# A change to a kernel

A Trainium2 kernel in raw Bass. Each change is traced through the code before it is run; then its result is given, and at the end why.

## The inputs

The reference program's inputs, by name, type and shape:

~~~text
x: float32 [64, 64, 256]
ctx_512: float32 [64, 64, 64]
L0_attn_Wq: float32 [16, 256, 16]
L0_attn_bq: float32 [16, 16]
L0_attn_Wk: float32 [4, 256, 16]
L0_attn_bk: float32 [4, 16]
L0_attn_Wv: float32 [4, 256, 16]
L0_attn_bv: float32 [4, 16]
L0_xattn_Wc: float32 [256, 256]
L0_xattn_bc: float32 [256]
L0_ffn_gate_weight: float32 [64, 256]
L0_ffn_Wg: float32 [64, 176, 256]
L0_ffn_Wu: float32 [64, 176, 256]
L0_ffn_Wd: float32 [64, 256, 176]
L0_ffn_Sg: float32 [352, 256]
L0_ffn_Su: float32 [352, 256]
L0_ffn_Sd: float32 [256, 352]
~~~

## The kernel

This version passes the check below. Parts that the changes do not touch are left out, as marked.

~~~python
import concourse.bass as bass
from concourse import mybir
from contextlib import ExitStack
F32 = mybir.dt.float32
BF16 = mybir.dt.bfloat16
I32 = mybir.dt.int32
U32 = mybir.dt.uint32
ALU = mybir.AluOpType
ACT = mybir.ActivationFunctionType
AX = mybir.AxisListType
B, S, E = 64, 64, 256
H, G, D = 16, 4, 16
NT = B * S // 128
GT = 4
NG = NT // GT
GB = 2 * GT
TOK = 128 * GT
HH = H // 2
HQ = H // 4
# ... lines 20 to 26 left out
NR = 3
NE, M = 64, 176
MH = M // 2
MS = 352
NGRP, TOPG, TOPK = 8, 3, 6
CAP = 96
EB = 8
# ... lines 34 to 56 left out
class Ring:
    def __init__(self, uses):
        self.uses = uses
        self.at = {name: j for j, (name, _) in enumerate(uses)}
    def bank(self, name):
# ... lines 62 to 64 left out
    def saved(self, name):
        j = self.at[name]
        who = self.uses[j][1]
        return who, sum(w == who for _, w in self.uses[:j + 1])
# ... lines 69 to 94 left out
def ring_uses():
    uses = []
    for m in range(FIRST, LAST):
# ... lines 98 to 114 left out
        elif m % 4 == 2:
# ... lines 116 to 119 left out
        elif m % 4 == 3:
            if 0 <= (m + 5) // 4 < 2 * NG:
                uses.append((("K", (m + 5) // 4), "act"))
            if routed((m - 7) // 4):
                uses += [(("XN0", (m - 7) // 4), "act"), (("XN1", (m - 7) // 4), "act")]
        else:
            if is_self((m + 4) // 4):
                uses.append((("Q0", (m + 4) // 4), "act"))
            if is_cross((m + 4) // 4):
                uses.append((("XT0", (m + 4) // 4), "act"))
# ... lines 130 to 135 stand in the diff
    X, ident, ident_bf, mask, half_pow, zeros = (mem[k] for k in ("X", "ident", "ident_bf", "mask", "half_pow", "zeros"))
    xh, xhT, qT, kT, kbd, vT, vbd, ET, E_, mx, mv, st, rstd, nmr, rc, att, oT = (
        mem[k] for k in ("xh", "xhT", "qT", "kT", "kbd", "vT", "vbd", "ET", "E", "mx", "amv", "ast", "arstd", "nmr",
                         "rc", "att", "oT"))
    Sc, O, banks = mem["Sc"], mem["O"], mem["ring"]
    xnT, gate, desc, pack, logT, lg, m4, r4, sc, gs, gs2, g8, gm, tmp, tmp2, t8, wa, rmv, rst, rrstd, rnmr = (
        mem[k] for k in ("xnT", "gate", "desc", "pack", "logT", "lg", "m4", "r4", "sc", "gs", "gs2", "g8", "gm", "tmp",
                         "tmp2", "t8", "wa", "rmv", "rst", "rrstd", "rnmr"))
    s_in, s_x0, s_x, s_ctx, n_in, n_x = (w[k] for k in ("s_in", "s_x0", "s_x", "s_ctx", "n_in", "n_x"))
# ... lines 145 to 157 left out
    s_sc = sem("scores")
    s_mx = sem("score_max")
    s_sub = sem("score_shift")
# ... lines 161 to 181 left out
    s_sm = sem("softmax_step")
    s_g8 = sem("groups_sorted")
# ... lines 184 to 189 stand in the diff
    s_wa = sem("weights")
    s_wk = sem("weights_t_saved")
    saver = {"act": s_act, "dve": s_dve}
    ring = Ring(ring_uses())
    KDMA = 16 * H
    def bank(name):
        return banks[ring.bank(name)]
    def saved(name):
        who, count = ring.saved(name)
        return saver[who], count
    def emptied(name):
        who, count = ring.emptied(name)
        return saver[who], count
    with nc.Block() as block:
        @block.sync
        def _(sp):
            def block_keys(g):
                if is_self(g):
                    sp.wait_ge(s_k, g + 1)
                else:
                    sp.wait_ge(*saved(("K", g)))
                if g >= 2:
                    sp.wait_ge(s_sc, 4 * (g - 1))
                for c in range(1 if g == 0 else 2):
                    for h in range(HH):
                        src = 16 * (2 * c + h // HQ)
                        sp.dma_start(kbd[g % 2][D * h:D * (h + 1), c, :, h % HQ, :],
                                     kT[src:src + D, :].rearrange("p (b k) -> p b k", k=S)).then_inc(s_kbd, 16)
# ... lines 218 to 243 left out
            for g in range(2 * NG):
# ... lines 245 to 253 left out
                if g == 1:
                    late_inputs()
                    sp.dma_start(w["rows"][NT * 128:, :], zeros[0:CAP, 0:E + NE]).then_inc(s_zd, 16)
# ... lines 257 to 262 stand in the diff
                    store_weights(g - 5)
            for k in range(2):
# ... lines 265 to 268 left out
        def _(pe):
            def empty_bank(name):
                if ring.emptied(name):
                    pe.wait_ge(*emptied(name))
                return bank(name)
# ... lines 274 to 281 left out
            def project(name, weight, g):
                out = empty_bank(name)
                pe.wait_ge(*saved(("XT1", g)))
# ... lines 285 to 302 left out
            def values_t(g):
                out = empty_bank(("VT", g))
                pe.wait_ge(*saved(("K", g)))
# ... lines 306 to 309 left out
            def scores(m):
                g, t = m // GT, m % GT
                cross = is_cross(g)
                if t == 0:
                    pe.wait_ge(s_kbd, KDMA * (g + 1))
                    pe.wait_ge(*saved(("XT1" if cross else "Q1", g)))
                if m >= 2:
                    pe.wait_ge(s_sub, m - 1)
                for c in range(2):
# ... lines 319 to 323 left out
                    for r, b in ((0, 0), (1, 0), (0, 1), (1, 1)):
                        rows = slice(64 * r, 64 * (r + 1))
                        at = 128 * t + 64 * b
# ... lines 327 to 330 left out
                last.then_inc(s_sc, 1)
            def probs_t(m):
                pe.wait_ge(s_exp, m + 1)
                for v in range(2):
                    out = empty_bank((f"TP{v}", m))
                    for j in range(4):
                        at = 512 * v + 128 * j
                        last = nc.tensor.transpose(out[:, 128 * j:128 * (j + 1)], E_[:, m % 2, at:at + 128], ident[:])
                    last.then_inc(s_fill, 1)
            def pv(m):
                g, t = m // GT, m % GT
                if t == 0:
                    if is_cross(g):
                        pe.wait_ge(s_vb, 2 * (g - NG + 1))
                    else:
                        pe.wait_ge(*saved(("VT", g)))
                pe.wait_ge(*saved(("TP1", m)))
# ... lines 348 to 364 left out
            def wc(m):
                out = empty_bank(("WC", m))
                pe.wait_ge(*saved(("OT", m)))
# ... lines 368 to 381 left out
            def logits(g):
                out = empty_bank(("LP", g))
                pe.wait_ge(*saved(("XN1", g)))
                for c in range(2):
                    last = nc.tensor.matmul(out[0:NE, :], gate[:, c, :], xnT[:, c, TOK * (g - NG):TOK * (g - NG + 1)],
                                            start=c == 0, stop=c == 1)
                last.then_inc(s_fill, 1)
            def logits_t(g):
                out = empty_bank(("LT", g))
                pe.wait_ge(*saved(("LP", g)))
# ... lines 392 to 395 left out
            def weights_t(g):
# ... lines 397 to 403 left out
                last.then_inc(s_packed, 1)
                pe.wait_ge(s_wa, g - NG + 1)
# ... lines 406 to 411 stand in the diff
                    pv(m - 1)
                if 0 <= m + 1 < 2 * NT:
# ... lines 414 to 416 left out
                if 0 <= m < 2 * NT:
# ... lines 418 to 431 left out
                elif m % 4 == 2:
# ... lines 433 to 436 left out
                elif m % 4 == 3:
# ... lines 438 to 441 left out
                else:
                    if is_self((m + 4) // 4):
                        queries((m + 4) // 4, 0)
                    if is_cross((m + 4) // 4):
# ... lines 446 to 451 stand in the diff
                act.wait_ge(s_rs, g + 1)
                if g >= 1:
                    act.wait_ge(s_fill, ring.filled((f"XT{t // 2}", g - 1)))
                nc.scalar.activation(xh[:, t, :], X[:, GT * (g % NG) + t, :], ACT.Identity,
                                     bias=nmr[:, g % 2, t:t + 1], scale=rstd[:, g % 2, t:t + 1]).then_inc(s_xh, 1)
            def xt(g, v):
                name = (f"XT{v}", g)
                act.wait_ge(s_fill, ring.filled(name))
                src = bank(name)[:].rearrange("p (t c q) -> p c t q", t=2, c=2)
                cols = slice(256 * v, 256 * (v + 1))
                if is_cross(g):
                    if v == 0:
                        act.wait_ge(s_sc, 4 * (g - 1))
                    nc.scalar.activation(qT[:, g % 2, :, cols].rearrange("p c (t q) -> p c t q", t=2), src,
                                         ACT.Identity, scale=SCALE).then_inc(s_act, 1)
                else:
                    nc.scalar.copy(xhT[:, g % 2, :, cols].rearrange("p c (t q) -> p c t q", t=2), src).then_inc(s_act, 1)
            def keys(g):
                name = ("K", g)
                act.wait_ge(s_fill, ring.filled(name))
# ... lines 472 to 487 left out
            def queries(g, c):
                if c == 0 and g >= 2:
                    act.wait_ge(s_sc, 4 * (g - 1))
                name = (f"Q{c}", g)
                act.wait_ge(s_fill, ring.filled(name))
                nc.scalar.activation(qT[:, g % 2, c, :], bank(name)[:], ACT.Identity,
                                     scale=SCALE, bias=w["bqs_sb"][:, c:c + 1]).then_inc(s_act, 1)
            def values(g):
                name = ("VT", g)
                act.wait_ge(s_fill, ring.filled(name))
# ... lines 498 to 506 left out
            def out_t(m):
                name = ("OT", m)
                act.wait_ge(s_fill, ring.filled(name))
                nc.scalar.copy(oT[:, m % 2].rearrange("p c q -> p (c q)"), bank(name)[:, 0:E]).then_inc(s_act, 1)
            def probs(m):
                if m >= 2:
                    act.wait_ge(s_pv, m - 1)
                for v in range(2):
                    name = (f"TP{v}", m)
                    act.wait_ge(s_fill, ring.filled(name))
                    nc.scalar.copy(ET[:, m % 2, 4 * v:4 * v + 4].rearrange("p j q -> p (j q)"),
                                   bank(name)[:]).then_inc(s_act, 1)
            def route_norm(g):
                act.wait_ge(s_rrs, g - NG + 1)
                if g >= NG + 2:
                    act.wait_ge(s_row[g % 2], 16 * ((g - NG) // 2))
                    act.wait_ge(s_fill, ring.filled(("XN1", g - 2)))
                else:
                    act.wait_ge(s_fill, ring.filled(("Q1", g - 2 if g - 2 < NG else NG - 1)))
# ... lines 526 to 529 left out
            def xn_t(g):
                for c in range(2):
                    name = (f"XN{c}", g)
                    act.wait_ge(s_fill, ring.filled(name))
                    nc.scalar.copy(xnT[:, c, TOK * (g - NG):TOK * (g - NG + 1)], bank(name)[:]).then_inc(s_act, 1)
            def logits(g):
                name = ("LP", g)
                act.wait_ge(s_fill, ring.filled(name))
                if g >= NG + 1:
                    act.wait_ge(s_fill, ring.filled(("LT", g - 1)))
                nc.scalar.copy(logT[:], bank(name)[0:NE, :]).then_inc(s_act, 1)
            def logit_exp(g):
                act.wait_ge(*saved(("LT", g)))
                nc.scalar.activation(lg[:], lg[:], ACT.Exp).then_inc(s_ex, 1)
            def weights_t(g):
                name = ("WP", g)
                act.wait_ge(s_fill, ring.filled(name))
                nc.scalar.copy(mem["wt"][weight_rows(g), half_cols(g)], bank(name)[0:NE, :]).then_inc(s_wk, 1)
            def exp(m):
                act.wait_ge(s_sub, m + 1)
                nc.scalar.activation(E_[:, m % 2, :], E_[:, m % 2, :], ACT.Exp).then_inc(s_exp, 1)
            def first_keys():
                act.wait_ge(s_k, 1)
                for h in range(HH):
# ... lines 554 to 559 stand in the diff
            for m in range(FIRST, LAST):
                if crossed(m - 2):
                    out_t(m - 2)
                if 0 <= m < 2 * NT:
# ... lines 564 to 586 left out
                elif m % 4 == 3:
                    if 0 <= (m + 5) // 4 < 2 * NG:
                        keys((m + 5) // 4)
                if 0 <= m + 1 < 2 * NT:
# ... lines 591 to 598 left out
                elif m % 4 == 2:
                    if is_self((m + 2) // 4):
                        values((m + 2) // 4)
                elif m % 4 == 3:
                    if routed((m - 7) // 4):
                        xn_t((m - 7) // 4)
                else:
                    if is_self((m + 4) // 4):
                        queries((m + 4) // 4, 0)
                    if is_cross((m + 4) // 4):
# ... lines 609 to 614 stand in the diff
                if g == 0 and t == 0:
                    dve.wait_ge(s_x0, 16)
# ... lines 617 to 626 left out
            def shift(m):
                dve.wait_ge(s_sc, m + 1)
                sc = Sc[m % 2][:].rearrange("p r (h k) -> p (r h) k", k=S)
                nc.vector.reduce_max(mx[:, m % 2, :], sc, AX.X).then_inc(s_mx, 1)
                if m >= 2:
                    dve.wait_ge(s_fill, ring.filled(("TP1", m - 2)))
                dve.wait_ge(s_mx, m + 1)
                nc.vector.tensor_tensor(E_[:, m % 2, :].rearrange("p (h k) -> p h k", k=S), sc,
                                        mx[:, m % 2, :].unsqueeze(2).to_broadcast([128, H, S]),
                                        ALU.subtract).then_inc(s_sub, 1)
# ... lines 637 to 640 left out
            def output(m):
                o = O[:, 0:H * VW].rearrange("p (h v) -> p h v", v=VW)
                if crossed(m - 2):
                    dve.wait_ge(s_fill, ring.filled(("OT", m - 2)))
# ... lines 645 to 650 left out
            def wc(m):
                name = ("WC", m)
                dve.wait_ge(s_fill, ring.filled(name))
                if m % GT == 0:
                    dve.wait_ge(s_b, m // GT - NG + 1)
                nc.vector.tensor_tensor(X[:, m - NT, :], bank(name)[:, 0:E], X[:, m - NT, :], ALU.add).then_inc(s_dve, 1)
            def route_stats(m):
                n = m - NT
                dve.wait_ge(s_dve, ring.saved(("WC", m))[1])
# ... lines 660 to 666 left out
            def logits(g):
                i, name = g - NG, ("LT", g)
                dve.wait_ge(s_fill, ring.filled(name))
# ... lines 670 to 697 left out
            def experts(g):
# ... lines 699 to 708 left out
                if i >= 2:
                    dve.wait_ge(s_fill, ring.filled(("WP", g - 2)))
# ... lines 711 to 754 left out
        def _(pool):
# ... lines 756 to 817 left out
            nc.gpsimd.memset(kbd[1][:], 0.0).then_inc(s_clr, 1)
# ... lines 819 to 831 left out
            for m in range(FIRST, LAST):
# ... lines 833 to 845 left out
                    keep((m - 11) // 4)
                if m % 4 == 0 and routed((m - 12) // 4):
# ... lines 848 to 854 stand in the diff
        out += [("U", g, u) for u in range(6)] + [("D", g, t) for t in range(GT)]
    return out
def moe_phase(nc, ctx, mem, w):
    def sem(name):
        return ctx.enter_context(nc.semaphore(f"m_{name}"))
    X, ident, xnT, key, wt, kw, nz, tk, outs, top1, low, left, cand, off, bits, top2, both, thr, top, tokf, slot, mark, lastk, sg, su, hT, sh, tokens, targets = (
        mem[k] for k in ("X", "ident", "xnT", "keys", "wt", "kw", "nz", "tk", "outs", "top1", "low", "left", "cand", "off", "bits", "top2", "both", "thr", "top", "tokf", "slot",
                         "mark", "lastk", "sg", "su", "hT", "sh", "tokens", "targets"))
    xg, xT, sil, hid, wcol, own, lastone, lastrow = (
# ... lines 864 to 888 stand in the diff
    s_sil = sem("silu")
    s_hid = sem("hidden")
# ... lines 891 to 907 left out
    s_list = sem("tokens_ready")
# ... lines 909 to 913 left out
    s_g = [sem(f"gathered{j}") for j in range(EB)]
# ... lines 915 to 923 left out
    s_l = [sem(f"last_stored{j}") for j in range(EB)]
# ... lines 925 to 931 left out
    def late_drained(k):
        kind, g, n = LATE[k]
        i = g - GE
# ... lines 935 to 937 left out
    with nc.Block() as block:
        @block.sync
        def _(sp):
# ... lines 941 to 949 stand in the diff
            for e in range(NE):
                if e + EB < NE:
                    sp.wait_ge(s_gu, e + 1)
                    sp.dma_start(wgu[:, e % EB, :], w["wgu"][e + EB]).then_inc(s_w[e % EB], 16)
                    sp.wait_ge(s_d, e + 1)
                    sp.dma_start(wd[:, e % EB, :], w["wd"][e + EB]).then_inc(s_w[e % EB], 16)
# ... lines 956 to 958 left out
            for j in range(EB):
                sp.wait_ge(s_l[j], 16 * (NE // EB))
            for h in range(2):
                sp.dma_start(lastsb[NE * h:NE * (h + 1), :], w["lasts"]).then_inc(s_last, 16)
# ... lines 963 to 965 left out
            sp.wait_ge(s_add, GE)
            for k in range(2):
                sp.wait_ge(s_s[k], 16 * NE // 2)
            for g in range(NG):
                sp.dma_start(y0[:, g], sums[0][g]).then_inc(s_y[g], 16)
                sp.dma_start(y1[g], sums[1][g]).then_inc(s_y[g], 16)
        @block.tensor
        def _(pe):
            def up(g, u, out):
                c, k = u // 2, u % 2
                m0, m = MC[c]
                for e in range(2):
                    last = nc.tensor.matmul(out[0:m, :], sgu[:, e, k * MS + m0:k * MS + m0 + m],
                                            xnT[:, e, TOK * g:TOK * (g + 1)], start=e == 0, stop=e == 1)
                return last
            def down(t, out):
                for c, (m0, m) in enumerate(MC):
                    last = nc.tensor.matmul(out, hT[0:m, c, 128 * t:128 * (t + 1)], sd[0:m, c, :],
                                            start=c == 0, stop=c == 2)
# ... lines 985 to 992 stand in the diff
                    if g >= 1:
                        pe.wait_ge(s_sh, 2 * (g - 1) + b + 1)
                    pe.wait_ge(s_hid, 3 * (g + 1))
                    down(2 * b, P[6 + b][:, 0:E])
                    down(2 * b + 1, P[6 + b][:, E:2 * E]).then_inc(s_dn, 1)
            def late(k):
                kind, g, n = LATE[k]
                out = P[6 + k % 2]
                if k < 2:
                    pe.wait_ge(s_sh, 2 * (GE - 1) + k + 1)
# ... lines 1003 to 1006 left out
                else:
                    pe.wait_ge(s_lhid, 3 * (g - GE + 1))
                    down(n, out[:, 0:E]).then_inc(s_late, 1)
            def rows_t(e):
                j = e % EB
                pe.wait_ge(s_g[j], 16 * (e // EB + 1))
                if e >= 2:
                    pe.wait_ge(s_xe, e - 1)
                for c in range(2):
                    last = nc.tensor.transpose(XP[e % 2][0:128, CAP * c:CAP * (c + 1)],
                                               xg[:, j, 128 * c:128 * (c + 1)], ident[0:CAP, 0:CAP])
                last.then_inc(s_x, 1)
            def gate_up(e):
                j = e % EB
                pe.wait_ge(s_w[j], 32 * (e // EB + 1))
# ... lines 1022 to 1024 left out
                for u in range(4):
                    for c in range(2):
                        last = nc.tensor.matmul(GP[e % 2][0:MH, CAP * u:CAP * (u + 1)],
                                                wgu[:, j, 4 * MH * c + MH * u:4 * MH * c + MH * (u + 1)],
                                                xT[:, e % 2, c, :], start=c == 0, stop=c == 1)
                last.then_inc(s_gu, 1)
            def expert_down(e):
                j = e % EB
                pe.wait_ge(s_h, e + 1)
                if e >= 2:
                    pe.wait_ge(s_o, e - 1)
                for u in range(2):
# ... lines 1037 to 1048 stand in the diff
            for k in range(AHEAD):
                late(k)
            for e in range(NE + 2):
# ... lines 1052 to 1063 left out
            pe.wait_ge(s_ladd, GT * (NG - GE))
            for b in range(2 * NG):
                if b >= 8:
                    pe.wait_ge(s_xo, b - 7)
                for t in range(2):
                    at = 256 * (b % NG) + 128 * t
                    rows = weight_rows(NG + b // 2)
                    last = nc.tensor.matmul(P[b % 8][:, E * t:E * (t + 1)], wt[rows, at:at + 128], lastsb[rows, :],
                                            start=True, stop=True)
                last.then_inc(s_ov, 1)
        @block.scalar
# ... lines 1075 to 1085 stand in the diff
                    act.wait_ge(s_dn, 2 * g + b + 1)
                    if g >= 1:
                        act.wait_ge(s_add, g)
                    nc.scalar.copy(sh[:, 2 * b:2 * b + 2, :].rearrange("p t e -> p (t e)"), P[6 + b][:]).then_inc(s_sh, 1)
            def late_silu(k):
                kind, g, n = LATE[k]
                if kind == "U" and n % 2 == 0:
                    c, m = n // 2, MC[n // 2][1]
                    act.wait_ge(s_late, k + 1)
                    if g == GE:
                        act.wait_ge(s_hid, 3 * GE)
                    else:
                        act.wait_ge(s_lhid, 3 * (g - GE - 1) + c + 1)
                    nc.scalar.activation(sg[0:m, c, :], P[6 + k % 2][0:m, :], ACT.Silu).then_inc(s_lsil, 1)
            def save(e):
# ... lines 1101 to 1103 left out
                nc.scalar.copy(xT[:, e % 2].rearrange("p c s -> p (c s)"), XP[e % 2][:, 0:2 * CAP]).then_inc(s_xe, 1)
            def silu(e):
# ... lines 1106 to 1108 left out
                nc.scalar.activation(sil[:, e % 2], GP[e % 2][0:MH, 0:2 * CAP], ACT.Silu).then_inc(s_esil, 1)
            gate(0)
            for g in range(1, GE):
                gate(g)
                save_down(g - 1)
            save_down(GE - 1)
            for k in range(AHEAD):
# ... lines 1116 to 1126 left out
            act.wait_ge(s_out, 16 * NG)
        @block.gpsimd
# ... lines 1129 to 1135 stand in the diff
            def add(g):
                pool.wait_ge(s_sh, 2 * (g + 1))
                nc.gpsimd.tensor_tensor(X[:, GT * g:GT * (g + 1), :], X[:, GT * g:GT * (g + 1), :], sh[:],
                                        ALU.add).then_inc(s_add, 1)
            def last_token():
                rows = slice(0, 128)
                pool.wait_ge(s_min, 4)
                pool.wait_ge(s_slot, 2)
                v = lastk[rows, 0:1]
                base, left = lastk[rows, 1:2], lastk[rows, 2:3]
                nc.gpsimd.tensor_scalar(base, v, -(UNIT - 1) / 2, ROUND, ALU.add, ALU.add).then_inc(s_bit, 1)
                pool.wait_ge(s_bit, 1)
                nc.gpsimd.tensor_scalar(base, base, -ROUND, None, ALU.add).then_inc(s_bit, 1)
                pool.wait_ge(s_bit, 2)
                nc.gpsimd.tensor_tensor(left, v, base, ALU.subtract).then_inc(s_bit, 1)
                nc.gpsimd.tensor_scalar(off[rows, :], off[rows, :], base, None, ALU.subtract).then_inc(s_bit, 1)
                for i in range(BT):
                    bit = float(2 ** (BT - 1 - i))
                    pool.wait_ge(s_bit, 4 + 2 * i)
                    nc.gpsimd.tensor_scalar(bits[rows, i:i + 1], left, bit, bit, ALU.is_ge, ALU.mult).then_inc(s_bit, 1)
                    pool.wait_ge(s_bit, 5 + 2 * i)
                    nc.gpsimd.tensor_tensor(left, left, bits[rows, i:i + 1], ALU.subtract).then_inc(s_bit, 1)
                pool.wait_ge(s_bit, 4 + 2 * BT)
                nc.gpsimd.tensor_scalar(bits[rows, :], bits[rows, :], 0.0, None, ALU.is_gt).then_inc(s_bit, 1)
                pool.wait_ge(s_bit, 5 + 2 * BT)
                nc.gpsimd.tensor_tensor(off[rows, :], off[rows, :], bits[rows, :], ALU.mult).then_inc(s_bit, 1)
                pool.wait_ge(s_bit, 6 + 2 * BT)
                nc.gpsimd.tensor_scalar(bits[rows, :], bits[rows, :], 0.0, -NOKEY, ALU.is_equal, ALU.mult).then_inc(s_bit, 1)
                pool.wait_ge(s_bit, 7 + 2 * BT)
                nc.gpsimd.tensor_tensor(off[rows, :], off[rows, :], bits[rows, :], ALU.add).then_inc(s_bit, 1)
            def gather(e):
                j = e % EB
                if e >= EB:
                    pool.wait_ge(s_x, e - EB + 1)
                    pool.wait_ge(s_wc, e - EB + 1)
                pool.indirect_dma_start(xg[:, j, :], None, w["rows"],
                                        bass.IndirectOffsetOnAxis(ap=tokens[:, e:e + 1], axis=0)).then_inc(s_g[j], 16)
            def scatter(e):
# ... lines 1174 to 1176 left out
                pool.indirect_dma_start(w["sums"][e % 2],
                                        bass.IndirectOffsetOnAxis(ap=targets[:, e:e + 1], axis=0),
                                        outs[:, e % EB, :], None, compute_op=ALU.add).then_inc(s_s[e % 2], 16)
            nc.gpsimd.iota(slot[:], pattern=[[UNIT, CAP]], base=0, channel_multiplier=0,
# ... lines 1181 to 1187 left out
            for m, fill in ((own, 0.0), (lastone, 1.0), (lastrow, float(NT * 128 + CAP - 1))):
                nc.gpsimd.affine_select(out=m[:], in_=m[:], compare_op=ALU.not_equal, fill=fill, base=-(CAP - 1),
                                        pattern=[[0, 1]], channel_multiplier=1).then_inc(s_one, 1)
            hidden(0)
            nc.gpsimd.tensor_scalar(nz[:], key[:], 0.0, NOKEY, ALU.is_equal, ALU.mult).then_inc(s_nz, 1)
# ... lines 1193 to 1204 stand in the diff
            pool.wait_ge(s_list, 1)
            for e in range(EB):
                gather(e)
            add(GE - 1)
            pool.wait_ge(s_list, 2)
            for e in range(NE):
                if e >= 3:
                    scatter(e - 3)
                if e + EB < NE:
                    gather(e + EB)
            for e in range(NE - 3, NE):
                scatter(e)
            for g in range(NG):
                pool.wait_ge(s_y[g], 32)
                nc.gpsimd.tensor_tensor(y0[:, g], y0[:, g], y1[g], ALU.add).then_inc(s_sum, 1)
        @block.vector
        def _(dve):
            def late_drain(k):
                kind, g, n = LATE[k]
                out = P[6 + k % 2]
                if kind == "U" and n % 2 == 1:
                    c, m = n // 2, MC[n // 2][1]
                    dve.wait_ge(s_late, k + 1)
                    dve.wait_ge(s_lsil, 3 * (g - GE) + c + 1)
                    nc.vector.tensor_tensor(hT[0:m, c, :], sg[0:m, c, :], out[0:m, :], ALU.mult).then_inc(s_lhid, 1)
# ... lines 1230 to 1233 left out
            def weights(e):
                j = e % EB
                dve.wait_ge(s_g[j], 16 * (e // EB + 1))
                nc.vector.tensor_scalar(wcol[:, j:j + 1], xg[:, j, E + e:E + e + 1], own[:], lastone[:],
                                        ALU.mult, ALU.add).then_inc(s_wc, 1)
            def hidden(e):
# ... lines 1240 to 1242 left out
                nc.vector.tensor_tensor(hid[:, e % 2].rearrange("p u s -> p (u s)"), sil[:, e % 2],
                                        GP[e % 2][0:MH, 2 * CAP:4 * CAP], ALU.mult).then_inc(s_h, 1)
            def weigh(e):
# ... lines 1246 to 1248 left out
                if e >= EB:
                    dve.wait_ge(s_s[e % 2], 16 * ((e - EB) // 2 + 1))
                    dve.wait_ge(s_l[j], 16 * (e // EB))
# ... lines 1252 to 1263 left out
            nc.vector.tensor_reduce(lastk[:, 3:4], nz[:], AX.X, ALU.min).then_inc(s_min, 1)
# ... lines 1265 to 1269 left out
            nc.vector.tensor_copy(lastk[NE:128, 4:5], lastk[0:NE, 3:4]).then_inc(s_min, 1)
            nc.vector.tensor_copy(lastk[0:NE, 4:5], lastk[NE:128, 3:4]).then_inc(s_min, 1)
# ... lines 1272 to 1274 left out
            nc.vector.tensor_tensor(lastk[:, 0:1], lastk[:, 3:4], lastk[:, 4:5], ALU.min).then_inc(s_min, 1)
# ... lines 1276 to 1293 left out
            nc.vector.tensor_copy(both[NE:128, 0:CAP], top2[0:NE, :]).then_inc(s_merge, 1)
            nc.vector.tensor_copy(both[NE:128, CAP:2 * CAP], top2[NE:128, :]).then_inc(s_merge, 1)
# ... lines 1296 to 1303 left out
            dve.wait_ge(s_mcut, CAP // 8)
            nc.vector.tensor_copy(thr[NE:128, :], top[NE:128, CAP - 2:CAP - 1]).then_inc(s_thr, 1)
# ... lines 1306 to 1308 left out
            nc.vector.tensor_reduce(lastk[NE:128, 2:3], off[NE:128, :], AX.X, ALU.max).then_inc(s_tok, 1)
            nc.vector.tensor_scalar(mark[NE:128, :], top[NE:128, :], 0.0, None, ALU.is_equal).then_inc(s_tok, 1)
            dve.wait_ge(s_tok, 1)
            nc.vector.tensor_scalar(lastk[NE:128, 5:6], lastk[NE:128, 2:3], float(-UNIT * NT * 128),
                                    NOKEY + UNIT * (CAP - 1), ALU.is_lt, ALU.mult).then_inc(s_tok, 1)
            dve.wait_ge(s_tok, 2)
            dve.wait_ge(s_slot, 1)
            nc.vector.tensor_tensor(mark[NE:128, :], mark[NE:128, :], slot[NE:128, :], ALU.mult).then_inc(s_tok, 1)
# ... lines 1317 to 1320 left out
            nc.vector.scalar_tensor_tensor(out=mark[NE:128, :], in0=top[NE:128, :], scalar=-1.0,
                                           in1=mark[NE:128, :], op0=ALU.mult, op1=ALU.add).then_inc(s_tok, 1)
# ... lines 1323 to 1328 left out
            nc.vector.tensor_copy(tokens[:], P[0][0:CAP, 0:NE]).then_inc(s_list, 1)
            dve.wait_ge(s_one, 6)
            nc.vector.tensor_scalar(targets[:], P[0][0:CAP, 0:NE], own[:], lastrow[:], ALU.mult,
                                    ALU.add).then_inc(s_list, 1)
# ... lines 1333 to 1351 left out
            dve.wait_ge(s_add, GE)
            dve.wait_ge(s_ladd, GT * (NG - GE))
# ... lines 1354 to 1360 left out
def decoder_layer(nc, x, ctx_rows, wq, bq, wk, bk, wv, bv, wc, bc, gate, sgu, sd, wgu, wd, out):
    ctx = ExitStack()
    with ctx:
        def sb(name, shape, dt=F32):
            return stack[-1].enter_context(nc.sbuf_tensor(name, shape, dt))
        def pb(name, shape, dt=F32):
            return stack[-1].enter_context(nc.psum_tensor(name, shape, dt))
        stack = [ctx]
        rows_d = nc.dram_tensor("rows_d", (NT * 128 + CAP, E + NE), F32, kind="Internal").ap()
        sums_d = [nc.dram_tensor(f"sum{k}_d", (NT * 128 + CAP, E), F32, kind="Internal").ap() for k in range(2)]
        lasts_d = nc.dram_tensor("lasts_d", (NE, E), F32, kind="Internal").ap()
        mem = {}
        mem["X"] = sb("X", [128, NT, E])
# ... lines 1374 to 1378 left out
        w = dict(gate=gate, x=x, ctx=ctx_rows, wq=wq, bq=bq, wk=wk, bk=bk, wv=wv, bv=bv, wc=wc, bc=bc, rows=rows_d,
                 sums=sums_d, lasts=lasts_d, wgu=wgu, wd=wd, sgu=sgu, sd=sd, out=out)
        mem["keys"] = sb("keys", [128, NB])
        mem["wt"] = sb("wt", [128, NT * 64])
# ... lines 1383 to 1388 stand in the diff
                            ("m4", [128, GT]), ("r4", [128, GT]), ("sc", [128, GT, NE]), ("gs", [128, GT * NGRP]),
                            ("gs2", [128, GT * NGRP]), ("g8", [128, GT, 8]), ("gm", [128, GT * NGRP]),
# ... lines 1391 to 1396 left out
        mem["mask"] = sb("mask", [128, HQ * S], BF16)
# ... lines 1398 to 1401 left out
        mem["nmr"] = sb("nmr", [128, 2, GT])
        mem["xh"] = sb("xh", [128, GT, E])
# ... lines 1404 to 1410 stand in the diff
        mem["E"] = sb("E", [128, 2, H * S])
        mem["mx"] = sb("mx", [128, 2, H])
# ... lines 1413 to 1419 left out
        w["bqs_sb"] = sb("bqs_sb", [128, 2])
        w["bkv_sb"] = sb("bkv_sb", [128, 1])
# ... lines 1422 to 1430 stand in the diff
        w["s_in"] = ctx.enter_context(nc.semaphore("inputs"))
        w["s_x0"] = ctx.enter_context(nc.semaphore("x_first"))
        w["s_x"] = ctx.enter_context(nc.semaphore("x_rest"))
        w["s_ctx"] = ctx.enter_context(nc.semaphore("ctx"))
        w["n_in"], w["n_x"] = 16 * 6, 16 * (NG - 1)
        with nc.Block() as block:
            @block.gpsimd
            def _(pool):
# ... lines 1439 to 1443 left out
                for h in range(2):
                    m = mem["mask"][64 * h:64 * (h + 1), :].rearrange("p (h k) -> p h k", k=S)
                    pool.wait_ge(s_const, h + 1)
                    nc.gpsimd.affine_select(out=m, in_=m, compare_op=ALU.is_ge, fill=MASKED,
                                            base=0, pattern=[[0, HQ], [-1, S]],
# ... lines 1449 to 1451 left out
                for h in range(2):
                    pool.wait_ge(s_const, 4 + h)
                    nc.gpsimd.iota(mem["desc"][NE * h:NE * (h + 1), :], pattern=[[-BT * UNIT, NB]],
                                   base=(NT * 128 - BT * NB * h) * UNIT, channel_multiplier=0,
                                   allow_small_or_imprecise_dtypes=True).then_inc(s_const, 1)
            @block.vector
            def _(dve):
# ... lines 1459 to 1461 left out
                nc.vector.memset(mem["kbd"][0][:], 0.0)
# ... lines 1463 to 1466 left out
            def _(sp):
                x_rows = x.rearrange("(n p) e -> p n e", p=128)
                sp.dma_start(mem["X"][:, 0:GT, :], x_rows[:, 0:GT, :]).then_inc(w["s_x0"], 16)
                sp.dma_start(w["wkv_sb"][:, :, 0:G * D], wk.rearrange("(c p) n -> p c n", p=128)).then_inc(w["s_in"], 16)
                sp.dma_start(w["wkv_sb"][:, :, G * D:], wv.rearrange("(c p) n -> p c n", p=128)).then_inc(w["s_in"], 16)
                sp.dma_start(w["bkv_sb"][0:64, :], bk).then_inc(w["s_in"], 16)
                sp.dma_start(w["bkv_sb"][64:128, :], bv).then_inc(w["s_in"], 16)
                sp.dma_start(w["bq_sb"][:], bq).then_inc(w["s_in"], 16)
                sp.dma_start(w["wq_sb"][:], wq.rearrange("(c p) n -> p c n", p=128)).then_inc(w["s_in"], 16)
# ... lines 1476 to 1486 stand in the diff
        moe = ExitStack()
        stack.append(moe)
        for name, shape in (("kw", [128, NB]), ("nz", [128, NB]), ("tk", [128, NT * 64]), ("outs", [CAP, EB, E]), ("top1", [128, CAP]),
# ... lines 1490 to 1497 stand in the diff
        moe_phase(nc, ctx, mem, w)
        for _ in range(2):
            stack.pop().close()
def kernel(**inputs):
# ... lines 1502 to 1504 left out
    a = {k.replace("L0_", ""): np.asarray(v) for k, v in inputs.items()}
# ... lines 1506 to 1508 left out
    arrays = {
        "x": a["x"].reshape(B * S, E),
        "ctx_rows": a["ctx_512"].reshape(B * S, G * D),
# ... lines 1512 to 1534 left out
~~~

## The check

Each version is built for the chip and then run in the instruction-level simulator with its race detector on. The run must end, and the outputs must be finite and agree with the reference within bounds. A version can fail by a data race, a semaphore race, a deadlock, NaN or inf, wrong values, a read of memory that it has not written, or a refusal by the build. The simulator fills memory that was never written with NaN and refuses most reads of bytes that still belong to an earlier tile.

## Change 1, to the kernel above

~~~diff
--- before.py
+++ after.py
@@ -130,6 +130,11 @@
             if routed((m - 8) // 4):
                 uses.append((("LP", (m - 8) // 4), "act"))
     return uses
+GE = 5
+MC = [(0, 128), (128, 128), (256, MS - 256)]
+AT = {2 * NT + k: (k,) for k in range(8)} | {2 * NT + 8: (8, 9)}
+SAVED = 6
+SOON = SAVED + 4
 def attention_phase(nc, ctx, mem, w):
     def sem(name):
         return ctx.enter_context(nc.semaphore(f"a_{name}"))
@@ -184,6 +189,9 @@
     s_gm = sem("group_step")
     s_t8 = sem("experts_sorted")
     s_te = sem("experts_step")
+    s_shw = sem("shared_weights")
+    s_shu = sem("shared_up")
+    s_shs = sem("shared_saved")
     s_pk = sem("pack_matrix")
     s_packed = sem("packed")
     s_blk = sem("blocks")
@@ -257,6 +265,11 @@
                 if 2 <= g <= NG + 1:
                     zero_rows(g - 2)
             for g in range(2 * NG, 2 * NG + 5):
+                if g == 2 * NG + 1:
+                    sp.wait_ge(s_sc, 4 * (2 * NG - 1))
+                    sp.dma_start(mem["sgu"], w["sgu"].rearrange("(c p) n -> p c n", p=128)).then_inc(s_shw, 16)
+                    sp.dma_start(mem["sd"][:, 0:2, :], w["sd"][0:256].rearrange("(c p) n -> p c n", p=128)).then_inc(s_shw, 16)
+                    sp.dma_start(mem["sd"][0:MS - 256, 2, :], w["sd"][256:MS]).then_inc(s_shw, 16)
                 if routed(g - 3):
                     store_rows(g - 3)
                 if routed(g - 5):
@@ -406,6 +419,21 @@
                 for t in range(GT):
                     last = nc.tensor.transpose(out[0:NE, 128 * t:128 * (t + 1)], wa[:, g % 2, t, weight_rows(g)], ident[:])
                 last.then_inc(s_fill, 1)
+            def shared_up(k):
+                i, u = k // 6, k % 6
+                (m0, n), half = MC[u // 2], u % 2
+                if k == 0:
+                    pe.wait_ge(s_shw, 48)
+                    pe.wait_ge(s_sub, 2 * NT)
+                if u == 0:
+                    pe.wait_ge(*saved(("XN1", NG + i)))
+                if k >= 4:
+                    pe.wait_ge(s_shs, k - 3)
+                for c in range(2):
+                    at = half * MS + m0
+                    last = nc.tensor.matmul(mem["banks"][(k + 2) % 4][0:n, :], mem["sgu"][:, c, at:at + n],
+                                            xnT[:, c, TOK * i:TOK * (i + 1)], start=c == 0, stop=c == 1)
+                last.then_inc(s_shu, 1)
             pe.wait_ge(s_in, n_in)
             for m in range(FIRST, LAST):
                 if 0 <= m - 1 < 2 * NT:
@@ -446,6 +474,8 @@
                         xt((m + 4) // 4, 0)
                     if routed((m - 8) // 4):
                         logits((m - 8) // 4)
+                for k in AT.get(m, ()):
+                    shared_up(k)
         @block.scalar
         def _(act):
             def normalize(g, t):
@@ -554,6 +584,10 @@
                     src = 16 * (2 + h // HQ)
                     act.dma_start(kbd[0][D * h:D * (h + 1), 1, :, h % HQ, :],
                                   kT[src:src + D, :].rearrange("p (b k) -> p b k", k=S)).then_inc(s_kbd, 16)
+            def shared_save(k):
+                n, half = MC[k // 2][1], k % 2
+                act.wait_ge(s_shu, k + 1)
+                nc.scalar.copy(mem["su" if half else "sg"][0:n, k // 2, :], mem["banks"][(k + 2) % 4][0:n, :]).then_inc(s_shs, 1)
             act.wait_ge(s_in, n_in)
             nc.scalar.mul(w["bqs_sb"][:], w["bq_sb"][:], SCALE).then_inc(s_bq, 1)
             act.wait_ge(s_bq, 1)
@@ -609,6 +643,9 @@
                         xt((m + 4) // 4, 0)
                     if routed((m - 8) // 4):
                         logits((m - 8) // 4)
+                for k in AT.get(m - 1, ()):
+                    if k < SAVED:
+                        shared_save(k)
         @block.vector
         def _(dve):
             def stats(g, t):
@@ -848,7 +885,6 @@
                     weigh((m - 12) // 4)
                 if 0 <= m - 1 < NT:
                     residual(m - 1)
-GE = 5
 def late_pieces():
     out = []
     for g in range(GE, NG):
@@ -864,25 +900,27 @@
         mem[k] for k in ("xg", "xT", "sil", "hid", "wcol", "own", "lastone", "lastrow"))
     lastsb = mem["lastsb"]
     P = mem["banks"]
-    sgu, sd, wgu, wd = w["sgu_sb"], w["sd_sb"], w["wgu_sb"], w["wd_sb"]
+    sgu, sd, wgu, wd = mem["sgu"], mem["sd"], w["wgu_sb"], w["wd_sb"]
     s_w = w["s_w"]
-    MC = [(0, 128), (128, 128), (256, MS - 256)]
     y0 = xnT[:].rearrange("p c n -> p (c n)").rearrange("p (g t e) -> p g t e", t=GT, e=E)
     wgu_words = wgu[:].rearrange("p j n -> p (j n)")
     y1 = [wgu_words[:, GT * E * g:GT * E * (g + 1)] for g in range(5)]
     y1 += [tk[:, GT * E * g:GT * E * (g + 1)] for g in range(2)]
-    y1 = [y.rearrange("p (t e) -> p t e", e=E) for y in y1] + [sh[:]]
+    y1 = [y.rearrange("p (t e) -> p t e", e=E) for y in y1] + [sh]
     sums = [y[0:NT * 128, :].rearrange("(g t p) e -> g p t e", p=128, t=GT) for y in w["sums"]]
     out_rows = w["out"].rearrange("(g t p) e -> g p t e", p=128, t=GT)
     XP, GP, DP = P[0:2], P[2:4], P[4:6]
     LATE = late_pieces()
     LU = {(g, u): k for k, (kind, g, u) in enumerate(LATE) if kind == "U"}
     LD = {(g, t): k for k, (kind, g, t) in enumerate(LATE) if kind == "D"}
-    AHEAD = 8
+    AHEAD = 2
+    SLOTS = {(NE - 1) * (k - AHEAD) // (len(LATE) - AHEAD): k for k in range(AHEAD, len(LATE))}
     def at_slot(e):
-        k = AHEAD + e // 2
-        return k if e % 2 == 0 and k < len(LATE) else None
-    s_in = sem("shared_weights")
+        return SLOTS.get(e)
+    def ups(g, u):
+        return 6 * g + u + 1 - SOON
+    def silus(g, u):
+        return u // 2 + 1 if g == 0 else 3 + 6 * (g - 1) + u + 1
     s_one = sem("columns")
     s_slot = sem("slots")
     s_up = sem("up")
@@ -941,9 +979,6 @@
             def store_last(e):
                 sp.wait_ge(s_o, e + 1)
                 sp.dma_start(w["lasts"][e:e + 1, :], outs[CAP - 1:CAP, e % EB, :]).then_inc(s_l[e % EB], 16)
-            sp.dma_start(sgu[:], w["sgu"].rearrange("(c p) n -> p c n", p=128)).then_inc(s_in, 16)
-            sp.dma_start(sd[:, 0:2, :], w["sd"][0:256].rearrange("(c p) n -> p c n", p=128)).then_inc(s_in, 16)
-            sp.dma_start(sd[0:MS - 256, 2, :], w["sd"][256:MS]).then_inc(s_in, 16)
             for j in range(EB):
                 sp.dma_start(wgu[:, j, :], w["wgu"][j]).then_inc(s_w[j], 16)
                 sp.dma_start(wd[:, j, :], w["wd"][j]).then_inc(s_w[j], 16)
@@ -985,8 +1020,10 @@
                 return last
             def early_up(g):
                 for u in range(6):
-                    if g >= 1:
-                        pe.wait_ge(s_sil, 6 * (g - 1) + u + 1)
+                    if ups(g, u) <= 0:
+                        continue
+                    if g >= 2:
+                        pe.wait_ge(s_sil, silus(g - 1, u))
                     up(g, u, P[u]).then_inc(s_up, 1)
             def early_down(g):
                 for b in range(2):
@@ -1037,12 +1074,10 @@
                     last = nc.tensor.matmul(DP[e % 2][0:CAP, 0:E], hid[:, e % 2, u, :],
                                             wd[:, j, E * u:E * (u + 1)], start=u == 0, stop=u == 1)
                 last.then_inc(s_d, 1)
-            pe.wait_ge(s_in, 48)
-            early_up(0)
             for g in range(1, GE):
                 early_up(g)
                 early_down(g - 1)
-            pe.wait_ge(s_sil, 6 * (GE - 1) + 1)
+            pe.wait_ge(s_sil, silus(GE - 1, 0))
             pe.wait_ge(s_tok, 7)
             nc.tensor.transpose(P[0][0:CAP, 0:NE], tokf[NE:128, :], ident[NE:128, NE:128]).then_inc(s_tt, 1)
             early_down(GE - 1)
@@ -1075,11 +1110,15 @@
         def _(act):
             def gate(g):
                 for c, (m0, m) in enumerate(MC):
-                    act.wait_ge(s_up, 6 * g + 2 * c + 1)
-                    if g >= 1:
-                        act.wait_ge(s_hid, 3 * (g - 1) + c + 1)
+                    if g == 0:
+                        nc.scalar.activation(sg[0:m, c, :], sg[0:m, c, :], ACT.Silu).then_inc(s_sil, 1)
+                        continue
+                    if ups(g, 2 * c) > 0:
+                        act.wait_ge(s_up, ups(g, 2 * c))
+                    act.wait_ge(s_hid, 3 * (g - 1) + c + 1)
                     nc.scalar.activation(sg[0:m, c, :], P[2 * c][0:m, :], ACT.Silu).then_inc(s_sil, 1)
-                    act.wait_ge(s_up, 6 * g + 2 * c + 2)
+                    if ups(g, 2 * c + 1) > 0:
+                        act.wait_ge(s_up, ups(g, 2 * c + 1))
                     nc.scalar.copy(su[0:m, c, :], P[2 * c + 1][0:m, :]).then_inc(s_sil, 1)
             def save_down(g):
                 for b in range(2):
@@ -1129,7 +1168,7 @@
         def _(pool):
             def hidden(g):
                 for c, (m0, m) in enumerate(MC):
-                    pool.wait_ge(s_sil, 6 * g + 2 * c + 2)
+                    pool.wait_ge(s_sil, silus(g, 2 * c + 1))
                     if g >= 1:
                         pool.wait_ge(s_dn, 2 * g)
                     nc.gpsimd.tensor_tensor(hT[0:m, c, :], sg[0:m, c, :], su[0:m, c, :], ALU.mult).then_inc(s_hid, 1)
@@ -1193,12 +1232,12 @@
             pool.wait_ge(s_nz, 1)
             nc.gpsimd.tensor_tensor(nz[:], nz[:], key[:], ALU.add).then_inc(s_nz, 1)
             hidden(1)
+            last_token()
             nc.gpsimd.iota(tk[:], pattern=[[-UNIT, NT * 64]], base=NT * 128 * UNIT, channel_multiplier=0,
                            allow_small_or_imprecise_dtypes=True).then_inc(s_tk, 1)
             add(0)
             hidden(2)
             add(1)
-            last_token()
             for g in range(3, GE):
                 hidden(g)
                 add(g - 1)
@@ -1383,6 +1422,16 @@
         early = ExitStack()
         stack.append(early)
         mem["xnT"] = sb("xnT", [128, 2, NT * 128])
+        mem["kbd"] = [sb(f"kbd{k}", [128, 2, GB, HQ, S]) for k in range(2)]
+        old = [k[:].rearrange("p c b h q -> p (c b h q)") for k in mem["kbd"]]
+        room = dict(sgu=(0, 0, 2, 2 * MS), sd=(0, 4 * MS, 3, E), sg=(0, 4 * MS + 3 * E, 3, TOK), su=(1, 0, 3, TOK),
+                    hT=(1, 3 * TOK, 3, TOK), sh=(1, 6 * TOK, GT, E))
+        for name, (k, at, c, n) in room.items():
+            mem[name] = old[k][:, at:at + c * n].rearrange("p (c n) -> p c n", n=n)
+        mem["Sc"] = [pb(f"Sc{k}", [128, 2, 512]) for k in range(2)]
+        mem["O"] = pb("O", [128, 512])
+        mem["ring"] = [pb(f"ring{k}", [128, 512]) for k in range(NR)]
+        mem["banks"] = [mem["Sc"][k // 2][:, k % 2] for k in range(4)] + [mem["O"][:]] + [r[:] for r in mem["ring"]]
         attn = ExitStack()
         stack.append(attn)
         for name, shape in (("gate", [128, 2, NE]), ("desc", [128, NB]), ("pack", [128, 128 // BT]), ("logT", [NE, TOK]), ("lg", [128, GT, NE]),
@@ -1404,7 +1453,6 @@
         mem["xhT"] = sb("xhT", [128, 2, 2, TOK])
         mem["qT"] = sb("qT", [128, 2, 2, TOK])
         mem["kT"] = sb("kT", [64, TOK])
-        mem["kbd"] = [sb(f"kbd{k}", [128, 2, GB, HQ, S]) for k in range(2)]
         mem["vT"] = sb("vT", [128, GB, 2, S])
         mem["vbd"] = sb("vbd", [128, 2, GB, G, 2, VW])
         mem["ET"] = sb("ET", [128, 2, H // 2, 128])
@@ -1422,9 +1470,6 @@
         w["bc_sb"] = sb("bc_sb", [128, E])
         w["ctxA"] = sb("ctxA", [128, 2, GT, G * D])
         w["ctx2"] = sb("ctx2", [128, 2, GB, G * D])
-        mem["Sc"] = [pb(f"Sc{k}", [128, 2, 512]) for k in range(2)]
-        mem["O"] = pb("O", [128, 512])
-        mem["ring"] = [pb(f"ring{k}", [128, 512]) for k in range(NR)]
         s_const = ctx.enter_context(nc.semaphore("constants"))
         s_zero = ctx.enter_context(nc.semaphore("const_fill"))
         s_vconst = ctx.enter_context(nc.semaphore("constants_dve"))
@@ -1476,11 +1521,8 @@
         attention_phase(nc, ctx, mem, w)
         attn.close()
         stack.pop()
-        mem["banks"] = [pb(f"bank{k}", [128, 512]) for k in range(8)]
         mem["tokens"] = sb("tokens", [CAP, NE], I32)
         mem["targets"] = sb("targets", [CAP, NE], I32)
-        w["sgu_sb"] = sb("sgu_sb", [128, 2, 2 * MS])
-        w["sd_sb"] = sb("sd_sb", [128, 3, E])
         w["wgu_sb"] = sb("wgu_sb", [128, EB, 8 * MH])
         w["wd_sb"] = sb("wd_sb", [MH, EB, 2 * E])
         w["s_w"] = [ctx.enter_context(nc.semaphore(f"expert_weights{j}")) for j in range(EB)]
@@ -1490,8 +1532,7 @@
                             ("low", [128, CAP]), ("left", [128, CAP]), ("cand", [128, BT, CAP]), ("off", [128, BT]), ("bits", [128, BT]),
                             ("top2", [128, CAP]), ("both", [128, 2 * CAP]),
                             ("thr", [128, 1]), ("top", [128, CAP]), ("tokf", [128, CAP]), ("slot", [128, CAP]),
-                            ("mark", [128, CAP]), ("lastk", [128, 6]), ("sg", [128, 3, TOK]), ("su", [128, 3, TOK]),
-                            ("hT", [128, 3, TOK]), ("sh", [128, GT, E]), ("lastsb", [128, E]), ("xg", [CAP, EB, E + NE]),
+                            ("mark", [128, CAP]), ("lastk", [128, 6]), ("lastsb", [128, E]), ("xg", [CAP, EB, E + NE]),
                             ("xT", [128, 2, 2, CAP]), ("sil", [MH, 2, 2 * CAP]), ("hid", [MH, 2, 2, CAP]),
                             ("wcol", [CAP, EB]), ("own", [CAP, 1]), ("lastone", [CAP, 1]), ("lastrow", [CAP, 1])):
             mem[name] = sb(name, shape)
~~~

### Trace

1. The diff, in order.
- `GE` moves up and `MC` moves to module level; `AT`, `SAVED = 6` and `SOON = 10` are new.
- Semaphores `s_shw`, `s_shu`, `s_shs` are new.
- SP loads `sgu` and `sd` at `g == 2 * NG + 1`.
- PE `shared_up(k)` runs ten matmul pairs into banks `(k + 2) % 4`.
- ACT `shared_save(k)` copies pieces 0 to 5 into `sg`/`su`.
- In the second phase, `sgu`, `sd`, `sg`, `su`, `hT`, `sh` become views of `kbd`, and `banks` are views of `Sc`, `O`, `ring`.
- `AHEAD` goes from 8 to 2, with `SLOTS`; `ups` and `silus` are new.
- The shared-weight DMAs, `s_in` and `early_up(0)` go. `gate(0)` runs in place; `last_token()` moves ahead of the `tk` iota.
- Allocation: `kbd` and the PSUM tensors move to the `early` stack; old buffers go.

2. Views. A `kbd` row holds 2*8*4*64 = 4096 floats. In `kbd[0]`: `sgu` 0..1408, `sd` 1408..2176, `sg` 2176..3712. In `kbd[1]`: `su` 0..1536, `hT` 1536..3072, `sh` 3072..4096. Nothing overlaps or leaves the row. `banks` has 4 + 1 + 3 = 8 entries of 512 floats. `[0:n, :]` and `[0:m, c, :]` suit these views, and `y1` uses `sh`. Second-phase SBUF changes by 32768 - 31232 = 1536 bytes; the total cannot be formed from printed lines, and the growth is small.

3. Can the new DMAs hit `kbd[0]` while scores still read it? NT = 32, NG = 8, GT = 4. Group 14 is the last even group, tiles 56 to 59. SP waits `s_sc >= 4 * (2 * NG - 1)` = 60, so tiles 0 to 59 have finished. The `kbd[0]` fills of group 14 were awaited by PE through `s_kbd`. `kbd[1]` is read by tiles 60 to 63, but the DMAs touch only `kbd[0]`. Three DMAs give 48, and PE waits 48, the full count, as the Trainium skill's DMA page requires. The last DMA covers 96 rows of chunk 2; `MC[2]` has m = 96, so the others are not read.

4. Could SP be stuck behind something that PE does only after tile 64? Before the load, SP has to finish g = 16: `store_rows(13)` and `store_weights(11)`. Group 13 has its `XN` uses at m = 59, and `weigh(11)` sits at m = 56. Both precede 64. The bodies of the stores are left out, but their groups are no later than these. No cycle appears.

5. Do the banks still hold scores? `shared_up(0)` waits `s_sub >= 64`; `shift(63)` increments it on its second read of `Sc`, after waiting for the max. All four banks are then free. Banks for k = 0..9 are 2,3,0,1,2,3,0,1,2,3. Reuse: k = 4 waits `s_shs >= 1` (k = 0 saved, bank 2); k = 6 waits 3 (k = 2, bank 0); k = 9 waits 6 (k = 5, bank 3). Saves run in order, so each count names its piece. ACT and PE never touch one bank unordered.

6. Do the loops reach these trips? Pool runs `weigh((m - 12) // 4)` over `range(FIRST, LAST)`; group 15 falls at m = 72. That makes LAST at least 73, if group 15 is weighed in that loop, and `AT`'s last key is 72. ACT saves k = 5 at m = 70. PE k = 4 at m = 68 needs a save done by ACT at m = 65. PE k = 5 at m = 69 needs m = 66. ACT's m never needs a later PE tile through `s_shu`. The operand `xnT` groups 0 and 1 wait `saved(("XN1", 8))` and `("XN1", 9)`.

7. `sg` and `su` writes: could `su` in `kbd[1]` be overwritten under scores of group 15? `shared_save(1)` waits `s_shu >= 2`; those matmuls issue after `s_sub` 64, which follows `s_sc` 64. It is ordered. Rows n = 128, 128, 96 match `MC`. ACT reads PSUM and writes fp32 SBUF, which is legal.

8. Second phase, PE. `ups(1, u)` = u - 3: u = 0..3 are skipped, u = 4, 5 give 1, 2. The skipped pieces are k = 6..9, in banks 0,1,2,3, exactly `P[u]`. u = 4, 5 write `P[4]` (`O`) and `P[5]` (`ring[0]`) without a wait; the attention `nc.Block()` ended before. Group 2 waits `silus(1, u)` = 4 + u.

9. ACT counts: `gate(0)` adds 3, `gate(1)` takes 4..9 in the order silu P[0], copy P[1], and so on. So `silus(1, u)` is exactly the read of `P[u]`. `hidden(0)` waits 1, 2, 3; `hidden(1)` waits 5, 7, 9. `gate(1)` overwrites `sg`/`su` chunk c only after `s_hid >= c + 1`. Before the token transpose, `silus(4, 0)` = 22 = 3 + 18 + 1, the first read of group 4. `rows_t` uses P[1] after `early_down(4)`, whose `s_hid >= 15` follows every gate read. The final `s_sil` total is now 27 rather than 30; no printed wait asks for more, and lines 1022 to 1024 and 1052 to 1063 are unseen.

10. Cycle check of first trips: PE does P[4], P[5], then `early_down(0)` on `s_hid` 3. Pool's `hidden(0)` needs only `gate(0)`. `hidden(1)` needs `s_dn` 2, from `early_down(0)`, and `s_sil` from `gate(1)`, which has its `s_up` 1 and 2. `early_up(2)` needs `gate(1)` only. This runs.

11. Does `last_token()` stall Pool for ever? It waits `s_min` 4 and `s_slot` 2. `s_min` starts with the reduce of `nz`, whose second Pool step is issued before `hidden(1)`. A deadlock needs DVE to wait on `s_tk` before `s_min` 4; the printed reduce and copies touch only `nz` and `lastk`, with lines 1252 to 1274 partly left out. Could it now write `off` or `bits` earlier than a DVE reader? The jumped `hidden(2)` and `add` calls wait on ACT and PE counts, which do not follow DVE there, so no ordering against DVE was lost.

12. Late slots: 3 groups of 10 give 30 pieces. The slot of k is 63*(k-2)//28: k = 2 at 0, 3 at 2, 4 at 4, 5 at 6, 6 at 9, k = 29 at 60. The step is 2.25, so keys are distinct, gaps are at least 2 and all lie under 64. `late(2)` and `late(3)` follow the prologue pieces 0 and 1; later pieces follow k - 2 by at least four slots. Calls go through `AHEAD` and `at_slot`, and LATE order keeps `D` before the next group's `U`. `hT` of group 5 is written after `s_late`, which on PE follows `early_down(4)`.

13. Removed `s_in`: `sgu` and `sd` readers in phase two follow the attention block, in which PE took `s_shw` 48. No printed wait on the old name in this phase remains.

14. Weighing: the riskiest new access is the DMA and saves into `kbd`, closed by `sp.wait_ge(s_sc, 4 * (2 * NG - 1))` and `pe.wait_ge(s_sub, 2 * NT)`. Bank reuse and the renumbered counts agree everywhere printed. What is left is the unseen `s_sil` or `s_tk` wait, a possible hang. The forecast is a pass.

Verdict before the run: it passes the check (chance of passing: 83 in 100).

### Result

The version failed with a data race.

~~~text
PsumBankConflict: PSUM bank conflict (core 0): PE WRITE(Sc0) and the earlier DVE READ(Sc0) both use PSUM bank 0, partitions 0-31, and nothing orders them: the earlier instruction is DVE instruction #806 and engine PE is only synchronized with DVE instructions through #805.
Prior Instruction I-10496 : DVE TensorScalarPtr wait:S[m_columns]>=6 out=[dt.int32@targets_set:[[64, 96], [1, 64]]] in=[dt.float32@Sc0_set:[[1024, 96], [1, 64]], dt.float32@own_set:[[1, 96], [1, 1]], dt.float32@lastrow_set:[[1, 96], [1, 1]]] op0=AluOpType.mult reverse0=False op1=AluOpType.add reverse1=False apply_transpose=False is_tensor_scalar_addr=False is_scalar_tensor_tensor=False is_tensor_tensor_scan=False negate_second_output=False  update:S[m_tokens_ready]++1
Current Instruction I-7683 :  PE Matmult wait:S[m_gathered0]>=16 out=[dt.float32@Sc0_set:[[1024, 128], [1, 96]]] in=[dt.float32@ident_set:[[128, 96], [1, 96]], dt.float32@xg_set:[[2560, 96], [1, 128]]] start_tensor_calc=True stop_tensor_calc=True is_transpose=True tile_size=(128, 128) tile_position=(0, 0) 
~~~

## Trying a fix

The earlier access is DVE's `targets` read of `P[0]`, its instruction #806, now a view of `Sc0`. The current one is `rows_t(0)`: its transpose waits only for `s_g[0]` at 16 and writes `XP[0]`, the same bank. Pool issues that gather after `s_list` 1, the `tokens` copy, so PE knows DVE only through #805. With `AHEAD = 8`, the prologue reached `late(6)`, a `D` piece waiting for `s_lhid` 3; DVE likely raises that after `targets`. `AHEAD = 2` stops the prologue at pieces 0 and 1, which removes that accidental order. PE needs the second `s_list` count before `rows_t(0)`. Waiting there keeps the new slots and leaves the gathers free; `rows_t(1)` and later writers follow in PE order. The printed reuses of `P[1]` to `P[5]` have their own waits.

~~~diff
--- before.py
+++ after.py
@@ -1047,4 +1047,6 @@
             def rows_t(e):
                 j = e % EB
+                if e == 0:
+                    pe.wait_ge(s_list, 2)
                 pe.wait_ge(s_g[j], 16 * (e // EB + 1))
                 if e >= 2:
~~~

The count of 2 comes from the `targets` instruction itself, so its read of bank 0 is complete before PE writes there. DVE needs `s_tt`, which PE issues earlier, and `s_one` 6 from Pool's early setup, so the printed code shows no cycle. No count or allocation changes. The remaining risk is another order that the longer prologue supplied, or a late-piece wait in the left-out loops. A pass is expected. Chance of passing: 84 in 100.

The patched version passed the check.

The pass confirms that waiting for `s_list` 2 before `rows_t(0)` closes the reported conflict and ends without a deadlock in the check; the patched version was not run on a chip. It cures the fault and keeps `AHEAD = 2`. PE now holds the first transpose, and what stands behind it in its queue, until the `targets` read is done. The try rightly marked as likely that DVE's late work follows that read, since lines are left out there. For the experts' first writes of `P[1]` to `P[5]`, a printed wait that covers ACT's gate reads is `s_hid` 15 in `early_down(4)`, earlier on PE.

## Why change 1 failed

A bank may be rewritten only after the last reader of the same quadrants, and a wait on the data that feeds the writer need not cover that reader. The unsafe wait in `rows_t(0)` was already in the passing kernel; the eight prologue pieces ahead of it on PE, some of which wait on DVE's late work, likely protected it.

The Trainium skill's PSUM page says a TensorE write and a VectorE read that overlap in time on one bank and quadrant raise PSUM_COLLISION and mostly give wrong read data. Whether the gather's delay would in practice prevent the overlap on a chip was not run.

The trace in hindsight. Step 12 fell short. It treated `AHEAD = 2` as a scheduling matter, checking slot numbers and late-bank reuse, but did not ask which waits the six pieces moved out of the prologue had supplied to `rows_t(0)`. Step 9 checked bank 1 (`rows_t` uses P[1]) against ACT's gate reads and never compared bank 0 with the DVE list reads. Step 14's claim that bank reuse agrees "everywhere printed" is therefore false: the reuse of bank 0 by `rows_t(0)` does not.

The printed code showed the gap in the writer's own waits. The Pool wait for 2 comes after the gathers of the first `EB` experts, so it does not protect PE's first write.

Step 11's test for a deadlock is too narrow: a DVE wait before `s_min` 4 on anything that comes after `last_token()` on Pool, directly or through another engine, would close a cycle, not only a wait on `s_tk`. The patched version ends, so there is no such wait. The hang that step 14 left open over an unseen `s_sil` or `s_tk` wait is not a fault: the patched version keeps those counts and ends.

To carry over. When work ahead of a bank's next writer on the same queue is cut or moved later, list the other engines' accesses to the quadrants of that bank that it writes. Check that the waits left on that queue, up to and including the writer's own, cover the last access of each engine, not only the one that feeds the writer's data.
